# A change to a kernel

A Trainium2 kernel in raw Bass. Each change is traced through the code before it is run; then its result is given, and at the end why.

## The inputs

From the reference program:

~~~python
kernel_name = 'mk_decoder_postln_d1_seqx_r4_e5bc86'
~~~

The reference program's inputs, by name, type and shape:

~~~text
x: float32 [4, 512, 512]
ctx_1024: float32 [4, 512, 256]
L0_attn_wq: float32 [512, 2048]
L0_attn_wk: float32 [512, 2048]
L0_attn_wv: float32 [512, 2048]
L0_attn_conv_q_w: float32 [2048, 4]
L0_attn_conv_k_w: float32 [2048, 4]
L0_attn_conv_v_w: float32 [2048, 4]
L0_attn_A_log: float32 [16]
L0_attn_dt_bias: float32 [2048]
L0_attn_proxy_w: float32 [128, 128]
L0_attn_unc_w: float32 [512, 64]
L0_attn_head_embed: float32 [16, 4]
L0_attn_mlp_w1: float32 [8, 32]
L0_attn_mlp_b1: float32 [32]
L0_attn_mlp_w2: float32 [32, 32]
L0_attn_mlp_b2: float32 [32]
L0_attn_bb_w: float32 [32]
L0_attn_bb_b: float32 [1]
L0_attn_bd_w: float32 [32]
L0_attn_bd_b: float32 [1]
L0_attn_lam_w: float32 [32]
L0_attn_lam_b: float32 [1]
L0_attn_ab_w: float32 [32]
L0_attn_ab_b: float32 [1]
L0_attn_ad_w: float32 [32]
L0_attn_ad_b: float32 [1]
L0_attn_g1_w: float32 [512, 128]
L0_attn_g2_w: float32 [128, 2048]
L0_attn_g2_b: float32 [2048]
L0_attn_onorm_w: float32 [128]
L0_attn_wo: float32 [2048, 512]
L0_xattn_in_proj_w: float32 [512, 256]
L0_xattn_conv_w: float32 [512, 4]
L0_xattn_conv_b: float32 [512]
L0_xattn_x_proj_w: float32 [48, 512]
L0_xattn_dt_proj_w: float32 [512, 16]
L0_xattn_dt_proj_b: float32 [512]
L0_xattn_A_log: float32 [512, 16]
L0_xattn_D: float32 [512]
L0_ffn_Wg: float32 [1408, 512]
L0_ffn_Wu: float32 [1408, 512]
L0_ffn_Wd: float32 [512, 1408]
L0_ffn_Wr: float32 [8, 512]
L0_ffn_Ag: float32 [8, 16, 512]
L0_ffn_Bg: float32 [8, 1408, 16]
L0_ffn_Au: float32 [8, 16, 512]
L0_ffn_Bu: float32 [8, 1408, 16]
L0_ffn_Ad: float32 [8, 16, 1408]
L0_ffn_Bd: float32 [8, 512, 16]
~~~

## The kernel

This version passes the check below. Parts that the changes do not touch are left out, as marked.

~~~python
import math
from contextlib import ExitStack
import concourse.bass as bass
from concourse import mybir
F32 = mybir.dt.float32
I32 = mybir.dt.int32
ALU = mybir.AluOpType
ACT = mybir.ActivationFunctionType
AX_X = mybir.AxisListType.X
P = 128
B, T, D = 4, 512, 512
DC = D // P
TT = T // P
H = 16
BINS = 64
HID = 32
EPS = 1e-6
NORM_EPS = 1e-5
LEVELS = 7
DI, DS, DR, CTX = 512, 16, 16, 256
# ... lines 21 to 28 left out
P_K, P_V, P_Q = 0, 1, 2
SLOW, FAST = 0, 1
NEG_K, QUERY = 0, 1
PAIRS = 2 * TT
C_G2B, C_BIAS1, C_DECAY = 12, 13, 14
UNITS = H * B
FINE = 5
BW = 32
HB = BW // 2
# ... lines 38 to 41 left out
S_K, S_V, S_VH, S_ERR = range(4)
# ... lines 43 to 47 left out
def compact(ap, h):
    return ap.rearrange("p x (s h) -> p x s h", h=h)
def sums_of(level, rates=slice(0, 2)):
# ... lines 51 to 57 left out
    def has(self, ahead):
        return 0 <= self.n + ahead < UNITS
    def due(self, ahead, per, count):
        return per * (self.n + ahead) + count
    def head_due(self, ahead, per, count):
        return per * ((self.n + ahead) // B) + count
    def head(self, ahead):
        return (self.n + ahead) // B
    def batch(self, ahead):
        return (self.n + ahead) % B
    def ring(self, ahead, size):
        return (self.n + ahead) % size
def need(engine, semaphore, value):
    if value > 0:
        engine.wait_ge(semaphore, value)
# ... lines 73 to 75 left out
def attn_stage(nc, io):
    with ExitStack() as ctx:
        def sb(name, shape, dt=F32):
            return ctx.enter_context(nc.sbuf_tensor("a_" + name, shape, dt))
        spent = io.setdefault("spent", [])
        def sem(name):
            spent.append(ctx.enter_context(nc.semaphore("a_" + name)))
            return spent[-1]
        pb = ctx.enter_context(nc.psum_tensor("a_pb", [P, 8, 512], F32))
        sum_w = sb("sum_w", [P, P + SUMS])
# ... lines 86 to 97 stand in the diff
        w1_diag = sb("w1_diag", [TT * 4, P])
# ... lines 99 to 105 left out
        taps = sb("taps", [P, 3, 4])
# ... lines 107 to 109 left out
        acc = sb("acc", [P, 3, T])
# ... lines 111 to 114 left out
        junk = sb("junk", [P, 2, TT, P])
        gram = sb("gram", [P, TT, 2, BW])
        dots = sb("dots", [P, TT, 2])
        vvh = sb("vvh", [P, TT])
# ... lines 119 to 124 stand in the diff
        feats_t = sb("feats_t", [TT * 4, P])
# ... lines 126 to 138 left out
        nq = sb("nq", [P, 2, 2, 2, T])
        ks = sb("ks", [P, 2, 2, T])
        apt_fine = sb("apt_fine", [P, PAIRS, 2, BW])
        apt = sb("apt", [P, 2, PAIRS, P])
# ... lines 143 to 151 left out
        state = sb("state", [P, 2, P])
# ... lines 153 to 169 stand in the diff
        r_psum = pb[:, RU, 0:2 * P].rearrange("p (r t) -> p r t", r=2)
# ... lines 171 to 173 left out
        o_psum = r_psum[:, SLOW]
# ... lines 175 to 178 left out
        x_psum = pb[:, INV, PAIRS * HB:2 * PAIRS * HB].rearrange("p (i t) -> p i t", i=PAIRS)
# ... lines 180 to 192 left out
        def fine_psum(level):
            return pb[:, level % 2, 0:2 * PAIRS * HB].rearrange("p (i k t) -> p i k t", i=PAIRS, k=2)
        def lo_hi(pair):
            lo = slice(2 * BW * pair, 2 * BW * pair + BW)
            return lo, slice(lo.stop, lo.stop + BW)
        def block_of(g):
# ... lines 199 to 205 stand in the diff
            sem("v_turned"), sem("v_kept"), sem("vhat"), sem("v_squared"), sem("vh_squared"))
        err_ready, vvh_ready, err_squared = sem("err_ready"), sem("vvh_ready"), sem("err_squared")
        gram_sum, gram_kept, dots_ready = sem("gram_sum"), sem("gram_kept"), sem("dots_ready")
# ... lines 209 to 223 left out
        kt_sum, kt_ready, r_sum, r0_ready, r_ready = (
# ... lines 225 to 232 stand in the diff
        const_in, zeroed, soft, bias_sum, bias_kept = (
# ... lines 234 to 254 left out
        with nc.Block() as block:
            @block.sync
            def _(sp):
# ... lines 258 to 260 left out
                def slot(s):
# ... lines 262 to 295 left out
                        rows_of(R_QUERY, 48)
# ... lines 297 to 304 stand in the diff
                            sp.dma_start(g2[:], io["g2"][s.head(-3) + 1]).then_inc(g2_in, 16)
                    if s.has(3) and s.batch(3) == B - 1 and s.n + 3 < UNITS - 1:
                        for i, landed in ((P_K, wk_in), (P_V, wv_in)):
                            hold(projected, s.due(3, 3, i + 1))
                            sp.dma_start(w_qkv[:, i], io["w_qkv"][s.head(3) + 1][:, i]).then_inc(landed, 16)
                sp.dma_start(w_qkv[:, P_K], io["w_qkv"][0][:, P_K]).then_inc(wk_in, 16)
# ... lines 311 to 313 left out
                for dst, src in ((small[:], "small"), (sum_w[:], "sum_w"), (proxy[:], "proxy"), (eye[:], "eye"),
# ... lines 315 to 317 left out
                    sp.dma_start(dst, io[src]).then_inc(const_in, 16)
                sp.dma_start(w_qkv[:, P_Q], io["w_qkv"][0][:, P_Q]).then_inc(wq_in, 16)
# ... lines 320 to 322 left out
                over_units(slot)
# ... lines 324 to 330 stand in the diff
            @block.tensor
            def _(pe):
                def project(s, ahead, i, k):
                    b = s.batch(ahead)
# ... lines 335 to 440 left out
                def recur_odd(s, c):
                    m2, chunk = s.ring(-1, 2), slice(c * P, (c + 1) * P)
                    pe.wait_ge(u_ready, s.due(-1, TT, c + 1))
                    if c == 0:
                        pe.wait_ge(apt_spread, s.due(-1, 1, 1))
# ... lines 446 to 456 stand in the diff
                        pe.wait_ge(kt_ready, s.due(-1, TT - 1, c + 1))
                        need(pe, state_ready, s.due(-1, TT - 1, c))
                        for rate in (SLOW, FAST):
                            mm = nc.tensor.matmul(s_psum[:, rate], kt_sb[:, rate], u_sb[:, rate],
# ... lines 461 to 516 left out
                def gram_kq(s):
                    pe.wait_ge(silued, s.due(2, 3, P_Q + 1))
                    pe.wait_ge(vh_squared, s.due(2, 1, 1))
                    for t in range(TT):
                        for g in range(BLOCKS):
                            at = slice(t * P + g * BW, t * P + (g + 1) * BW)
                            mm = nc.tensor.matmul(gram_psum[block_of(g), t], kq[:, s.ring(2, 4), NEG_K, at],
# ... lines 524 to 535 stand in the diff
                    nc.tensor.matmul(rows_psum, vals[:].rearrange("p q c -> p (q c)"), sum_w[:],
                                     start=True, stop=True).then_inc(rows_sum, 1)
                def gate_logits(s):
                    pe.wait_ge(g2_in, s.head_due(-3, 16, 16))
                    if s.has(2):
                        pe.wait_ge(convolved, s.due(2, 3, P_Q + 1))
                    need(pe, gate_ready, s.due(-3, 1, 0))
                    b = s.batch(-3)
                    nc.tensor.matmul(pb[:, KQ_BANK], g2[:], g_t[:, b * T:(b + 1) * T],
# ... lines 545 to 552 stand in the diff
# ... lines 553 to 609 left out
                def slot(s):
# ... lines 611 to 629 left out
                    if late.has(0):
# ... lines 631 to 638 stand in the diff
                        project(late, 3, P_K, 0)
                    if s.n == UNITS + 1:
# ... lines 641 to 755 left out
            def _(act):
# ... lines 757 to 797 left out
                def scale_r0(s):
# ... lines 799 to 801 left out
                    for rate in (SLOW, FAST):
                        last = nc.scalar.activation(r_sb[:, rate], v_tok[:, s.ring(-1, 4), 0], ACT.Copy,
                                                    scale=beta_v[:, s.ring(-1, 4), rate, 0:1])
                    last.then_inc(r0_ready, 1)
                def copy_kt(s, c):
                    act.wait_ge(kt_sum, s.due(-1, TT - 1, c + 1))
                    need(act, s_sum, s.due(-1, TT - 1, c))
                    nc.scalar.copy(kt_sb[:], kt_psum).then_inc(kt_ready, 1)
                def hide_1(s):
                    if s.batch(1) == 0:
                        head_col(bias1, s, 1, C_BIAS1)
                    act.wait_ge(hid1_sum, s.due(1, 1, 1))
# ... lines 814 to 827 stand in the diff
                    nc.scalar.activation(hid2[:], hop, ACT.Silu, bias=small[:, 5:6]).then_inc(hid2_ready, 1)
                def tanh_t(s):
                    act.wait_ge(z_ready, s.due(1, 1, 1))
                    need(act, vals_ready, s.due(1, 1, 0))
                    nc.scalar.activation(t_out[:], z_out[:], ACT.Tanh, scale=0.5).then_inc(t_ready, 1)
# ... lines 833 to 878 left out
                def copy_ks(s):
                    need(act, kt_sum, s.due(-1, TT - 1, TT - 1))
                    act.wait_ge(silued, s.due(1, 3, P_K + 1))
                    odd = right(kq[:, s.ring(1, 4), NEG_K:NEG_K + 1], 1)
                    nc.scalar.copy(right(ks[:, s.ring(1, 2)], 1), spread(odd, [P, 2, T // 2, 1])).then_inc(ks_ready, 1)
                def log_err(s):
# ... lines 885 to 893 stand in the diff
                    lo, hi = lo_hi(0)
                    nc.scalar.copy(x_half[hi, :, lo], xy32_psum[hi])
# ... lines 896 to 908 left out
                def exp_e1(s):
                    act.wait_ge(rows_in, s.due(1, 48, 16))
                    need(act, nq_decayed, s.due(0, LEVELS, 1))
                    nc.scalar.activation(e1[:], rows[:, R_AMP:6], ACT.Exp, scale=decay[:]).then_inc(e1_ready, 1)
                def exp_tot(s):
                    if s.batch(1) == 0:
                        head_col(decay, s, 1, C_DECAY)
                    act.wait_ge(sums_in, s.due(1, 16, 16))
# ... lines 917 to 926 stand in the diff
                        last = nc.scalar.copy(y_inv[0:P // 2, s.ring(0, 2), pairs_of(rate), P // 2:P],
                                              y64_psum[half_of(rate)])
                    last.then_inc(y64_ready, 1)
                def copy_feats(s):
                    act.wait_ge(feats_sum, s.due(2, 1, 1))
                    need(act, hid1_sum, s.due(2, 1, 0))
                    nc.scalar.copy(feats_t[:], hop[0:TT * 4]).then_inc(feats_kept, 1)
                def ssm_first(step):
                    v_bank = pb[:, V_BANK]
                    if step < ET:
                        act.wait_ge(first_projected, step + 1)
                        nc.scalar.activation(first_tap[:, step], v_bank, ACT.Copy,
                                             scale=first_cols[:, step, 3:4]).then_inc(first_tapped, 1)
# ... lines 940 to 976 left out
                def slot(s):
# ... lines 978 to 1002 left out
                    if s.n == UNITS + 1:
                        ssm_first(FIRST_DBL)
                    if late.has(1):
                        tanh_t(late)
                    if late.has(-1):
                        copy_kt(late, 1)
                    if late.has(2):
# ... lines 1010 to 1012 left out
                    if s.n == UNITS + 1:
                        ssm_first(FIRST_DT)
                    if late.has(-1):
                        copy_u(late, 1)
                    if late.has(-2):
                        square_o(late)
                    if late.has(1):
                        copy_rows(late)
                    if late.has(-1):
# ... lines 1022 to 1034 left out
                    if s.n == UNITS + 1:
# ... lines 1036 to 1043 stand in the diff
                        copy_32(late)
# ... lines 1045 to 1068 left out
                    if late.has(0):
# ... lines 1070 to 1077 stand in the diff
                        ssm_first(FIRST_EXP)
# ... lines 1079 to 1104 left out
                    if s.has(2):
                        tap(s, 2, P_Q)
                    if s.n == UNITS - 1:
# ... lines 1108 to 1119 stand in the diff
                nc.scalar.activation(cols[:, 10], cols[:, 10], ACT.Ln, bias=1.0).then_inc(soft, 1)
# ... lines 1121 to 1123 left out
            def _(dve):
# ... lines 1125 to 1141 stand in the diff
                    dve.wait_ge(silued, s.due(1, 3, P_K + 1))
                    need(dve, kt_sum, s.due(-1, TT - 1, TT - 1))
                    even = left(kq[:, s.ring(1, 4), NEG_K:NEG_K + 1], 1)
                    nc.vector.tensor_tensor(left(ks[:, s.ring(1, 2)], 1), spread(even, [P, 2, T // 2, 1]),
                                            right(e1[:], 1), ALU.mult).then_inc(ks_decayed, 1)
                def decay_nq(s, level):
                    hs, n2 = 1 << level, s.ring(0, 2)
# ... lines 1149 to 1175 left out
                def keep(s, level):
# ... lines 1177 to 1185 left out
                    nc.vector.copy_predicated(
                        right(apt_fine[:].rearrange("p i k t -> p (i k) t"), hs),
                        spread(compact(mask_u[:, level:level + 1], hs), [P, 2 * PAIRS, HB // hs, hs]),
                        compact(src.rearrange("p i k t -> p (i k) t"), hs)).then_inc(kept, 1)
                def grow(s, level):
                    hs = 1 << level
                    dve.wait_ge(x_sum, s.due(0, FINE - 1, level))
# ... lines 1193 to 1200 stand in the diff
                    dve.wait_ge(vals_ready, s.due(0, 1, 1))
                    need(dve, apt_spread, s.due(-1, 1, 1))
                    dve.sem_inc(passed, 1)
                    nc.vector.copy_predicated(
                        apt_fine[:, :, QUERY], spread(eye_i[:].unsqueeze(1), [P, PAIRS, BW]),
                        spread(diag[:, s.ring(0, 2)].unsqueeze(2), [P, PAIRS, BW])).then_inc(diag_set, 1)
                def seed_y(s):
                    dve.wait_ge(y_reset, s.due(0, 1, 1))
# ... lines 1209 to 1217 stand in the diff
                    dve.wait_ge(s_sum, s.due(-1, TT - 1, c + 1))
# ... lines 1219 to 1247 left out
                def dot_vvh(s):
# ... lines 1249 to 1251 left out
                    for t in range(TT):
                        last = nc.vector.tensor_tensor_reduce(
# ... lines 1254 to 1277 stand in the diff
                    nc.vector.reciprocal(invs[:], dens[:]).then_inc(invs_ready, 1)
                def prepare_nq(s, kind):
                    free, count, landed = ((r_sum, TT - 1, 32), (o_sum, TT, 48))[kind]
                    dve.wait_ge(silued, s.due(1, 3, P_Q + 1))
                    dve.wait_ge(rows_in, s.due(1, 48, landed))
                    need(dve, free, s.due(-1, count, count))
                    part = nq[:, s.ring(1, 2), kind]
# ... lines 1285 to 1324 left out
                def slot(s):
# ... lines 1326 to 1331 left out
                        keep(late, 1)
# ... lines 1333 to 1339 stand in the diff
                    if s.n == UNITS:
# ... lines 1341 to 1348 left out
                        residual(late, 1)
# ... lines 1350 to 1355 stand in the diff
                    if late.has(2):
# ... lines 1357 to 1372 left out
                        gate_o(late)
# ... lines 1374 to 1379 stand in the diff
                    if late.has(0):
                        keep(late, 4)
# ... lines 1382 to 1394 stand in the diff
                        ssm_first(2)
                    if late.has(1):
# ... lines 1397 to 1402 stand in the diff
                        first_ks(late)
                    if late.has(1):
                        prepare_nq(late, QUERY)
# ... lines 1406 to 1412 stand in the diff
                        ssm_first(3)
                    if s.n == UNITS - 1:
# ... lines 1415 to 1426 left out
                for i in range(3):
                    nc.vector.tensor_copy(taps[:, i], head_cols[:, 0, 4 * i:4 * i + 4]).then_inc(taps_ready, 1)
                for src, dst in ((small[:, 6:11], cols[:, 5, 0:5]), (small[:, 11:16], b_out[:])):
                    for o, base, delta, op in ((0, 0, 1, ALU.subtract), (1, 0, 1, ALU.add),
# ... lines 1431 to 1437 stand in the diff
                dve.wait_ge(zeroed, 1)
                nc.vector.tensor_scalar(head_cols[:, 0:H, C_G2B], head_cols[:, 0:H, C_G2B], 0.5, None, ALU.mult)
# ... lines 1440 to 1445 left out
            def _(pool):
# ... lines 1447 to 1473 left out
                def norms_dens(s):
# ... lines 1475 to 1487 left out
                    pool.sem_inc(passed, 1)
# ... lines 1489 to 1491 left out
                    nc.gpsimd.tensor_scalar(dens[:, 2], dens[:, 2], EPS, None, ALU.add).then_inc(dens_ready, 1)
                    b = s.batch(2)
                    pool.wait_ge(ent_ready, 1 if s.n == -2 else 2)
# ... lines 1495 to 1500 stand in the diff
                    need(pool, o_sum, s.due(-2, TT, TT))
                    pool.sem_inc(passed, 1)
# ... lines 1503 to 1531 left out
                def reset_y(s):
                    if s.has(0):
                        pool.drain()
                        pool.wait_ge(xy32_sum, s.due(0, 1, 1))
                        pool.sem_inc(passed, 1)
                    nc.gpsimd.tensor_copy(y_fine[:], spread(eye[:].unsqueeze(1), [P, PAIRS, BW])).then_inc(y_reset, 1)
                def slot(s):
                    late = s.at(-1)
                    if late.has(1):
# ... lines 1541 to 1546 stand in the diff
# ... lines 1547 to 1549 left out
                    if late.has(1):
# ... lines 1551 to 1558 stand in the diff
                over_units(slot)
def norm_deviation(act, stats, eps_col, var_ready, dev_ready, due):
    act.wait_ge(var_ready, due)
    act.activation(stats[:, :, 6:7], stats[:, :, 7:8], ACT.Sqrt, bias=eps_col[:]).then_inc(dev_ready, 1)
# ... lines 1563 to 1575 left out
        last = dve.tensor_scalar(out[:, i], sums[:, i], stats[:, i, 8:9], stats[:, i, 6:7],
                                 ALU.subtract, ALU.mult)
    return last
def ssm_block_stage(nc, io):
    with ExitStack() as ctx:
        def sb(name, shape):
            return ctx.enter_context(nc.sbuf_tensor("m_" + name, shape, F32))
        def ps(name, shape):
            return ctx.enter_context(nc.psum_tensor("m_" + name, list(shape), F32))
        def sem(name):
            return ctx.enter_context(nc.semaphore("m_" + name))
        ROWS, LEAD = 3, 4
# ... lines 1588 to 1593 stand in the diff
# ... lines 1594 to 1596 left out
        cols = sb("cols", [P, ET, 4 + 1 + 1 + 1 + DS])
# ... lines 1598 to 1614 left out
        w_o = io["big"][:, 0:H * D].rearrange("p (h d) -> p h d", h=H)
        o_t = io["big"][:, H * D:].rearrange("p (q h t) -> p q h t", q=2, h=H)
# ... lines 1617 to 1627 left out
        MEAN, VAR, DEV, SHIFT = 8, 9, 10, 11
# ... lines 1629 to 1634 stand in the diff
        neg_a_ready = sem("neg_a_ready")
        projected = sem("projected")
        tapped = sem("tapped")
        convolved = sem("convolved")
# ... lines 1639 to 1698 left out
        with nc.Block() as block:
# ... lines 1700 to 1705 stand in the diff
                sp.dma_start(ident[:], io["ident"]).then_inc(weights, 16)
# ... lines 1707 to 1763 left out
            def _(pe):
# ... lines 1765 to 1794 left out
                def project(b, tt, head):
# ... lines 1796 to 1802 stand in the diff
                    mm = nc.tensor.matmul(p_o[:], o_t[:, q % 2, head], w_o[:, head], start=(head == 0), stop=(head == H - 1),
                                          skip_group_check=True)
                    if head == H - 1:
# ... lines 1806 to 1884 left out
            def _(act):
# ... lines 1886 to 1963 left out
                def decay(j):
# ... lines 1965 to 1969 left out
                    if row >= 2 and et == 0:
# ... lines 1971 to 1982 stand in the diff
# ... lines 1983 to 2181 left out
def mlp_stage(nc, io):
    with ExitStack() as ctx:
        def sb(name, shape, dt=F32):
            return ctx.enter_context(nc.sbuf_tensor("f_" + name, shape, dt))
        def sem(name):
            return ctx.enter_context(nc.semaphore("f_" + name))
        pb = ctx.enter_context(nc.psum_tensor("f_pb", [P, 8, 512], F32))
        ident, w_r, before = io["ident_sb"], io["w_r_sb"], io["before_sb"]
        eps_col = sb("eps_col", [P, 1])
# ... lines 2191 to 2205 left out
        gate = sb("gate", [P, 3, T])
# ... lines 2207 to 2256 left out
        stored = sem("stored")
# ... lines 2258 to 2480 left out
def layouts(inputs, np):
    a = {k.replace("L0_", ""): np.asarray(v) for k, v in inputs.items()}
    def pack(x):
        return np.ascontiguousarray(x)
# ... lines 2485 to 2487 left out
        return pack(np.kron(np.eye(TT, dtype=np.float32), x))
    ident = np.eye(P, dtype=np.float32)
# ... lines 2490 to 2504 left out
    out["w1_embed"] = pack(np.tile(a["attn_mlp_w1"][4:8], (1, B)))
    out["embed_t"] = pack(a["attn_head_embed"].T)
    out["small"] = pack(np.concatenate([
        np.tile(a["attn_mlp_w1"][0:4].T, (B, 1)),
# ... lines 2509 to 2517 stand in the diff
    out["w_qkv"] = pack(np.concatenate([heads, np.zeros_like(heads[:1])]))
    out["g2"] = pack(a["attn_g2_w"].reshape(P, H, P).transpose(1, 0, 2))
# ... lines 2520 to 2526 left out
    for level in range(FINE):
# ... lines 2528 to 2546 left out
    out["before"] = pack(np.tile(np.tril(np.ones((E, E), np.float32), -1)[None], (P, 1, 1)))
# ... lines 2548 to 2554 left out
    io = {n: nc.dram_tensor("in_" + n, a.shape, mybir.dt.from_np(a.dtype), kind="ExternalInput").ap()
          for n, a in arrays.items()}
# ... lines 2557 to 2559 left out
        io[name] = nc.dram_tensor(name, shape, F32, kind="Internal").ap()
# ... lines 2561 to 2574 left out
~~~

## The check

Each version is built for the chip and then run in the instruction-level simulator with its race detector on. The run must end, and the outputs must be finite and agree with the reference within bounds. A version can fail by a data race, a semaphore race, a deadlock, NaN or inf, wrong values, a read of memory that it has not written, or a refusal by the build. The simulator fills memory that was never written with NaN and refuses most reads of bytes that still belong to an earlier tile. The race detector takes semaphore waits and drains, with what follows from them, as order. Queue order serves between TensorE's matmuls and transposes, except in the row-tile case below; on another engine it does not order a compute instruction's write after an earlier compute instruction's read, whatever the distance. It also counts as data races, when nothing orders them, two engines on one PSUM bank and 32-partition quadrant, reads included; two matmuls from different row tiles of one tiling mode into one bank and quadrant; and two Pool instructions in which different Q7 cores both read or both write the same 16 partitions, the cores being counted from each operand's start partition. A wait on an engine's compute instruction covers its earlier compute instructions. Most reads of SBUF or PSUM bytes last written under another tensor's name are refused, padding included.

## Change 1, to the kernel above

~~~diff
--- before.py
+++ after.py
@@ -86,12 +86,9 @@
         ident = sum_w[:, 0:P]
         eye = sb("eye", [P, BW])
         eye_i = sb("eye_i", [P, BW], I32)
-        mean_w = sb("mean_w", [P, P])
-        eps_col = sb("eps_col", [P, 1])
-        onorm_half = sb("onorm_half", [P, 1])
         mask_u = sb("mask_u", [P, FINE, HB], I32)
         mask_l = sb("mask_l", [P, FINE, HB], I32)
-        small = sb("small", [P, 49])
+        small = sb("small", [P, 48])
         x_t = io["shared"]
         g_t = sb("g_t", [P, B * T])
         head_cols = sb("head_cols", [P, H + 1, 15])
@@ -119,6 +116,7 @@
         squares = sb("squares", [P, 4, TT])
         norms = sb("norms", [P, 4, TT])
         halves = sb("halves", [P, 4, TT])
+        minus_halves = sb("minus_halves", [P, TT])
         dens = sb("dens", [P, 3, TT])
         invs = sb("invs", [P, 3, TT])
         feats = sb("feats", [P, TT, 4])
@@ -153,17 +151,17 @@
         r_sb = sb("r_sb", [P, 2, P])
         u_sb = sb("u_sb", [P, 2, P])
         kt_sb = sb("kt_sb", [P, 2, P])
-        o_t = sb("o_t", [P, 4, T])
-        o_sq = sb("o_sq", [P, T])
-        logs_o = sb("logs_o", [P, T])
-        rroot_rows = sb("rroot_rows", [P, T])
+        o_tok = sb("o_tok", [P, 4, TT, P])
+        o_even = sb("o_even", [P, TT, P])
+        o_out = sb("o_out", [P, 2, T])
+        o_squares = sb("o_squares", [P, 3, TT])
         lgs = nq[:].rearrange("p n k r t -> p (n k r t)")[:, 0:3 * B * TT * BINS].rearrange("p (q i n) -> p q i n", q=3, n=BINS)
-        g1 = o_sq[:].rearrange("p (k c) -> p k c", k=DC)
-        unc = logs_o[:, 0:DC * BINS].rearrange("p (k n) -> p k n", k=DC)
-        w1_embed = logs_o[0:4, DC * BINS:DC * BINS + P]
-        embed_t = logs_o[0:4, DC * BINS + P:DC * BINS + P + H]
-        cols = rroot_rows[:, 0:12 * B * TT].rearrange("p (q i) -> p q i", q=12)
-        chunk_rows = rroot_rows[:, 12 * B * TT:12 * B * TT + TT]
+        g1 = o_even[:]
+        unc = o_out[:, 0, 0:DC * BINS].rearrange("p (k n) -> p k n", k=DC)
+        w1_embed = o_out[0:4, 0, DC * BINS:DC * BINS + P]
+        embed_t = o_out[0:4, 0, DC * BINS + P:DC * BINS + P + H]
+        cols = o_out[:, 1, 0:12 * B * TT].rearrange("p (q i) -> p q i", q=12)
+        chunk_rows = o_out[:, 1, 12 * B * TT:12 * B * TT + TT]
         gate = sb("gate", [P, T])
         KQ_BANK, V_BANK, INV, RU, KT_S, HOP = 2, 3, 4, 5, 6, 7
         v_psum = pb[:, V_BANK].rearrange("p (c t) -> p c t", c=TT)
@@ -199,7 +197,7 @@
             return slice(g * BW, (g + 1) * BW)
         wk_in, wv_in, wq_in, g2_in = sem("wk_in"), sem("wv_in"), sem("wq_in"), sem("g2_in")
         rows_out, rows_in, sums_in = sem("rows_out"), sem("rows_in"), sem("sums_in")
-        o_stored = (sem("o_stored0"), sem("o_stored1"), sem("o_stored2"), sem("o_stored3"))
+        o_stored = (sem("o_stored0"), sem("o_stored1"))
         projected = sem("projected")
         taps_ready, tapped, convolved, silued = sem("taps_ready"), sem("tapped"), sem("convolved"), sem("silued")
         v_turned, v_kept, vhat, v_squared, vh_squared = (
@@ -225,8 +223,9 @@
             sem("kt_sum"), sem("kt_ready"), sem("r_sum"), sem("r0_ready"), sem("r_ready"))
         u_sum, u_ready, o_sum, o_kept, s_sum, state_ready = (
             sem("u_sum"), sem("u_ready"), sem("o_sum"), sem("o_kept"), sem("s_sum"), sem("state_ready"))
-        o_squared, mean_sum, mean_logged, rroot_ready = (
-            sem("o_squared"), sem("mean_sum"), sem("mean_logged"), sem("rroot_ready"))
+        o_squared, rroot_ready, o_scaled, o_turned = (
+            sem("o_squared"), sem("rroot_ready"), sem("o_scaled"), sem("o_turned"))
+        tap_added, grown = sem("tap_added"), sem("grown")
         gate_sum, gate_ready, o_ready = sem("gate_sum"), sem("gate_ready"), sem("o_ready")
         cleared, passed = sem("cleared"), sem("passed")
         x_in = [sem(f"x_in{b}") for b in range(B)]
@@ -297,8 +296,8 @@
                     if s.has(-3):
                         hold(o_ready, s.due(-3, 1, 1))
                         b = s.batch(-3)
-                        sp.dma_start(io["attn_o"][s.head(-3)][:, b * T:(b + 1) * T], o_t[:, s.ring(-3, 4)]
-                                     ).then_inc(o_stored[s.ring(-3, 4)], 16)
+                        sp.dma_start(io["attn_o"][s.head(-3)][:, b * T:(b + 1) * T], o_out[:, s.ring(-3, 2)]
+                                     ).then_inc(o_stored[s.ring(-3, 2)], 16)
                         if b == B - 1 and s.n - 3 < UNITS - 1:
                             hold(gate_sum, s.due(-3, 1, 1))
                             hold(g2_in, s.head_due(-3, 16, 16))
@@ -324,7 +323,7 @@
                 sp.wait_ge(first_dbl_ready, 1)
                 sp.dma_start(io["ssm_bc"][0], first_dbl[DR:]).then_inc(first_dbl_stored, 16)
                 for stored in o_stored:
-                    sp.wait_ge(stored, 16 * UNITS // 4)
+                    sp.wait_ge(stored, 16 * UNITS // 2)
                 for landed in (wk_in, wv_in, wq_in):
                     sp.wait_ge(landed, 16 * H)
                 sp.wait_ge(first_dbl_stored, 16)
@@ -446,11 +445,11 @@
                         pe.wait_ge(kept_32, s.due(-1, 1, 1))
                         pe.wait_ge(kept_64, s.due(-1, 1, 1))
                     for rate in (SLOW, FAST):
-                        mm = nc.tensor.matmul(o_psum, u_sb[:, rate], apt[:, m2, rate * TT + c],
+                        mm = nc.tensor.matmul(o_psum, apt[:, m2, rate * TT + c], u_sb[:, rate],
                                               start=(rate == SLOW), stop=(rate == FAST and c == 0))
                     if c:
                         for rate in (SLOW, FAST):
-                            mm = nc.tensor.matmul(o_psum, state[:, rate], nq[:, m2, QUERY, rate, chunk],
+                            mm = nc.tensor.matmul(o_psum, nq[:, m2, QUERY, rate, chunk], state[:, rate],
                                                   start=False, stop=(rate == FAST))
                     mm.then_inc(o_sum, 1)
                     if c < TT - 1:
@@ -524,12 +523,14 @@
                                                   kq[:, s.ring(2, 4), :, at], start=True, stop=True,
                                                   tile_position=(0, g * BW))
                     mm.then_inc(gram_sum, 1)
-                def mean_square(s):
-                    pe.wait_ge(o_squared, s.due(-2, 1, 1))
+                def turn_o(s):
+                    pe.wait_ge(o_scaled, s.due(-3, 1, 1))
                     if s.has(1):
                         pe.wait_ge(z_ready, s.due(1, 1, 1))
                         pe.wait_ge(rows_kept, s.due(1, 1, 1))
-                    nc.tensor.matmul(pb[:, HOP], mean_w[:], o_sq[:], start=True, stop=True).then_inc(mean_sum, 1)
+                    for t in range(TT):
+                        mm = nc.tensor.transpose(pb[:, HOP, t * P:(t + 1) * P], o_even[:, t], ident)
+                    mm.then_inc(o_turned, 1)
                 def turn_rows(s):
                     pe.wait_ge(vals_ready, s.due(1, 1, 1))
                     need(pe, dots_ready, s.due(1, 1, 1))
@@ -545,8 +546,8 @@
                                      start=True, stop=True).then_inc(gate_sum, 1)
                 def turn_feats(s):
                     pe.wait_ge(feats_ready, s.due(2, 1, 1))
-                    if s.has(-2):
-                        pe.wait_ge(mean_logged, s.due(-2, 1, 1))
+                    if s.has(-3):
+                        pe.wait_ge(o_ready, s.due(-3, 1, 1))
                     nc.tensor.matmul(hop[0:TT * 4], feats[:].rearrange("p c f -> p (c f)"), ident,
                                      start=True, stop=True).then_inc(feats_sum, 1)
                 def hidden_1(s):
@@ -631,8 +632,8 @@
                         w_fine_sum(late, 2)
                     if late.has(-1):
                         recur_odd(late, 1)
-                    if late.has(-2):
-                        mean_square(late)
+                    if late.has(-3):
+                        turn_o(late)
                     if late.has(0):
                         products(late, 4)
                     if late.has(3):
@@ -814,14 +815,23 @@
                     need(act, hid2_sum, s.due(1, 1, 0))
                     nc.scalar.activation(hid1[:], hop, ACT.Silu, bias=bias1[:]).then_inc(hid1_ready, 1)
                 def square_o(s):
+                    act.drain()
                     act.wait_ge(o_kept, s.due(-2, TT, TT))
-                    need(act, mean_sum, s.due(-2, 1, 0))
-                    nc.scalar.activation(o_sq[:], o_t[:, s.ring(-2, 4)], ACT.Square).then_inc(o_squared, 1)
+                    need(act, rroot_ready, s.due(-2, 1, 0))
+                    for t in range(TT):
+                        last = nc.scalar.activation(junk[:, 0, t], o_tok[:, s.ring(-2, 4), t], ACT.Square,
+                                                    accum_out=o_squares[:, 0, t:t + 1])
+                    last.then_inc(o_squared, 1)
+                def scale_o(s):
+                    act.wait_ge(rroot_ready, s.due(-3, 1, 1))
+                    need(act, o_turned, s.due(-3, 1, 0))
+                    for t in range(TT):
+                        last = nc.scalar.activation(o_even[:, t], o_tok[:, s.ring(-3, 4), t], ACT.Copy,
+                                                    scale=o_squares[:, 2, t:t + 1])
+                    last.then_inc(o_scaled, 1)
                 def copy_o(s, c):
                     act.wait_ge(o_sum, s.due(-1, TT, c + 1))
-                    if c == 0 and s.has(-5):
-                        act.wait_ge(o_stored[s.ring(-1, 4)], stored_due(s))
-                    nc.scalar.copy(o_t[:, s.ring(-1, 4), c * P:(c + 1) * P], o_psum).then_inc(o_kept, 1)
+                    nc.scalar.copy(o_tok[:, s.ring(-1, 4), c], o_psum).then_inc(o_kept, 1)
                 def hide_2(s):
                     act.wait_ge(hid2_sum, s.due(1, 1, 1))
                     need(act, out_sum, s.due(1, 1, 0))
@@ -885,9 +895,6 @@
                     act.wait_ge(normed, s.due(2, 1, 1))
                     need(act, feats_sum, s.due(2, 1, 0))
                     nc.scalar.activation(feats[:, :, 3], norms[:, S_ERR], ACT.Ln, bias=1.0).then_inc(l1p_ready, 1)
-                def log_mean(s):
-                    act.wait_ge(mean_sum, s.due(-2, 1, 1))
-                    nc.scalar.activation(logs_o[:], pb[:, HOP], ACT.Ln, bias=eps_col[:]).then_inc(mean_logged, 1)
                 def copy_xy32(s):
                     act.wait_ge(xy32_sum, s.due(0, 1, 1))
                     need(act, w_sum, s.due(-1, 6, 6))
@@ -917,10 +924,6 @@
                     need(act, state_ready, s.due(-1, TT - 1, TT - 1))
                     nc.scalar.activation(tot[:, s.ring(1, 2)], amp_sums[:], ACT.Exp,
                                          scale=decay[:]).then_inc(tot_ready, 1)
-                def root_rows(s):
-                    act.drain()
-                    need(act, o_ready, s.due(-2, 1, 0))
-                    nc.scalar.activation(rroot_rows[:], logs_o[:], ACT.Exp, scale=-0.5).then_inc(rroot_ready, 1)
                 def copy_y64(s):
                     act.wait_ge(y64_sum, s.due(0, 1, 1))
                     for rate in (SLOW, FAST):
@@ -1036,8 +1039,8 @@
                         ssm_first(FIRST_DT + 1)
                     if late.has(-1):
                         copy_u(late, 2)
-                    if late.has(-2):
-                        log_mean(late)
+                    if late.has(-3):
+                        scale_o(late)
                     if late.has(-1):
                         copy_o(late, 2)
                     if late.has(0):
@@ -1070,8 +1073,6 @@
                         copy_64(late)
                     if s.has(-1):
                         scale_r0(s)
-                    if late.has(-2):
-                        root_rows(late)
                     if s.n == UNITS + 2:
                         ssm_first(FIRST_LN)
                     if s.n == UNITS + 1:
@@ -1108,12 +1109,10 @@
                         ssm_first(1)
                     if s.has(1):
                         hide_1(s)
-                def stored_due(s):
-                    return 16 * ((s.n - 5) // 4 + 1)
                 act.wait_ge(const_in, 16 * CONSTANTS)
-                nc.scalar.activation(cols[:, 8], small[:, 17:33], ACT.Exp)
-                nc.scalar.activation(cols[:, 9], small[:, 33:49], ACT.Relu)
-                nc.scalar.activation(cols[:, 10], small[:, 33:49], ACT.Abs)
+                nc.scalar.activation(cols[:, 8], small[:, 16:32], ACT.Exp)
+                nc.scalar.activation(cols[:, 9], small[:, 32:48], ACT.Relu)
+                nc.scalar.activation(cols[:, 10], small[:, 32:48], ACT.Abs)
                 act.drain()
                 nc.scalar.activation(cols[:, 10], cols[:, 10], ACT.Exp, scale=-1.0)
                 act.drain()
@@ -1125,17 +1124,17 @@
                 def load_taps(s, ahead, i):
                     nc.vector.tensor_copy(taps[:, i].unsqueeze(1), head_cols[:, bass.ds(s.head(ahead) + 1, 1), 4 * i:4 * i + 4]
                                           ).then_inc(taps_ready, 1)
-                def convolve(s, ahead, i):
-                    dve.wait_ge(tapped, s.due(ahead, 3, i + 1))
+                def convolve(s, ahead, i, d):
+                    if d == 1:
+                        dve.wait_ge(tapped, s.due(ahead, 3, i + 1))
+                    else:
+                        dve.wait_ge(tap_added, s.due(ahead, 6, 2 * i + d - 1))
                     src = pb[:, V_BANK if i == P_V else KQ_BANK]
-                    for d in range(1, 4):
-                        last = nc.vector.scalar_tensor_tensor(acc[:, i, d:T], src[:, 0:T - d], taps[:, i, 3 - d:4 - d],
-                                                              acc[:, i, d:T], ALU.mult, ALU.add)
-                        if d < 3:
-                            dve.drain()
-                    last.then_inc(convolved, 1)
-                    if s.batch(ahead) == B - 1:
-                        dve.drain()
+                    last = nc.vector.scalar_tensor_tensor(acc[:, i, d:T], src[:, 0:T - d], taps[:, i, 3 - d:4 - d],
+                                                          acc[:, i, d:T], ALU.mult, ALU.add)
+                    last.then_inc(convolved if d == 3 else tap_added, 1)
+                    if d == 3 and s.batch(ahead) == B - 1:
+                        dve.wait_ge(convolved, s.due(ahead, 3, i + 1))
                         load_taps(s, ahead, i)
                 def first_ks(s):
                     dve.wait_ge(e1_ready, s.due(1, 1, 1))
@@ -1193,8 +1192,9 @@
                     dve.sem_inc(passed, 1)
                     nc.vector.copy_predicated(
                         left(x_fine[:], hs), spread(compact(mask_l[:, level:level + 1], hs), [P, PAIRS, HB // hs, hs]),
-                        compact(x_psum, hs))
-                    dve.drain()
+                        compact(x_psum, hs)).then_inc(grown, 1)
+                def turn_x(s, level):
+                    dve.wait_ge(grown, s.due(0, FINE, level + 1))
                     nc.vector.transpose(y_fine[:].rearrange("p i t -> p (i t)"),
                                         x_fine[:].rearrange("p i t -> p (i t)")).then_inc(xy_ready, 1)
                 def set_diag(s):
@@ -1209,9 +1209,9 @@
                     dve.sem_inc(passed, 1)
                     nc.vector.copy_predicated(
                         right(y_fine[:], 1), spread(compact(mask_u[:, 0:1], 1), [P, PAIRS, HB, 1]),
-                        compact(fine_psum(0)[:, :, NEG_K], 1))
+                        compact(fine_psum(0)[:, :, NEG_K], 1)).then_inc(grown, 1)
                 def turn_x0(s):
-                    dve.drain()
+                    dve.wait_ge(grown, s.due(0, FINE, 1))
                     nc.vector.transpose(x_fine[:].rearrange("p i t -> p (i t)"),
                                         y_fine[:].rearrange("p i t -> p (i t)")).then_inc(xy_ready, 1)
                 def new_state(s, c):
@@ -1254,24 +1254,26 @@
                             junk[:, 1, t], v_tok[:, s.ring(2, 4), t], v_psum[:, t], 1.0, 0.0, ALU.mult, ALU.add,
                             vvh[:, t:t + 1])
                     last.then_inc(vvh_ready, 1)
-                def gram_dots(s):
+                def gram_pick(s):
                     dve.wait_ge(gram_sum, s.due(2, 1, 1))
+                    need(dve, dots_ready, s.due(2, 1, 0))
                     nc.vector.tensor_tensor(
                         gram[:].rearrange("p c k t -> p (c k) t"), gram_psum.rearrange("p c k t -> p (c k) t"),
                         spread(eye[:].unsqueeze(1), [P, 2 * TT, BW]), ALU.mult).then_inc(gram_kept, 1)
-                    dve.drain()
+                def gram_dots(s):
+                    dve.wait_ge(gram_kept, s.due(2, 1, 1))
                     need(dve, normed, s.due(2, 1, 0))
                     need(dve, vals_ready, s.due(2, 1, 0))
                     nc.vector.tensor_reduce(dots[:].rearrange("p c k -> p (c k)"),
                                             gram[:].rearrange("p c k t -> p (c k) t"), AX_X, ALU.add
                                             ).then_inc(dots_ready, 1)
                 def gate_o(s):
-                    dve.wait_ge(rroot_ready, s.due(-3, 1, 1))
-                    o = o_t[:, s.ring(-3, 4)]
-                    nc.vector.scalar_tensor_tensor(o, o, onorm_half[:], rroot_rows[:], ALU.mult, ALU.mult)
-                    dve.drain()
+                    dve.wait_ge(o_turned, s.due(-3, 1, 1))
                     dve.wait_ge(gate_ready, s.due(-3, 1, 1))
-                    nc.vector.scalar_tensor_tensor(o, gate[:], 1.0, o, ALU.add, ALU.mult).then_inc(o_ready, 1)
+                    if s.has(-5):
+                        dve.wait_ge(o_stored[s.ring(-3, 2)], 16 * ((s.n - 3) // 2))
+                    nc.vector.scalar_tensor_tensor(o_out[:, s.ring(-3, 2)], gate[:], 1.0, pb[:, HOP],
+                                                   ALU.add, ALU.mult).then_inc(o_ready, 1)
                 def invert(s):
                     dve.wait_ge(dens_ready, s.due(2, 1, 1))
                     need(dve, vals_ready, s.due(2, 1, 0))
@@ -1333,7 +1335,11 @@
                     if late.has(0):
                         decay_nq(late, 1)
                     if late.has(2):
-                        convolve(late, 2, P_Q)
+                        convolve(late, 2, P_Q, 1)
+                    if late.has(2):
+                        convolve(late, 2, P_Q, 2)
+                    if late.has(2):
+                        convolve(late, 2, P_Q, 3)
                     if s.n == -1:
                         lower(1)
                         sum_widths(1)
@@ -1350,6 +1356,8 @@
                     if late.has(0):
                         grow(late, 1)
                     if late.has(0):
+                        turn_x(late, 1)
+                    if late.has(0):
                         keep(late, 2)
                     if late.has(0):
                         decay_nq(late, 3)
@@ -1374,6 +1382,8 @@
                     if late.has(0):
                         grow(late, 2)
                     if late.has(0):
+                        turn_x(late, 2)
+                    if late.has(0):
                         decay_nq(late, 5)
                     if late.has(-1):
                         new_state(late, 2)
@@ -1382,13 +1392,21 @@
                     if late.has(-1):
                         residual(late, 3)
                     if late.has(2):
+                        gram_pick(late)
+                    if late.has(2):
                         gram_dots(late)
                     if late.has(0):
                         grow(late, 3)
+                    if late.has(0):
+                        turn_x(late, 3)
                     if s.has(0):
                         set_diag(s)
                     if late.has(3):
-                        convolve(late, 3, P_K)
+                        convolve(late, 3, P_K, 1)
+                    if late.has(3):
+                        convolve(late, 3, P_K, 2)
+                    if late.has(3):
+                        convolve(late, 3, P_K, 3)
                     if s.n == -1:
                         lower(2)
                     if s.n == UNITS:
@@ -1397,6 +1415,8 @@
                         prepare_nq(late, NEG_K)
                     if late.has(0):
                         grow(late, 4)
+                    if late.has(0):
+                        turn_x(late, 4)
                     if late.has(0):
                         decay_nq(late, 6)
                     if late.has(1):
@@ -1406,7 +1426,11 @@
                     if late.has(2):
                         invert(late)
                     if s.has(2):
-                        convolve(s, 2, P_V)
+                        convolve(s, 2, P_V, 1)
+                    if s.has(2):
+                        convolve(s, 2, P_V, 2)
+                    if s.has(2):
+                        convolve(s, 2, P_V, 3)
                     if s.n == -1:
                         sum_widths(2)
                     if s.n == UNITS:
@@ -1431,7 +1455,6 @@
                                                (3, 3, 4, ALU.subtract), (4, 3, 4, ALU.add)):
                         nc.vector.tensor_tensor(dst[:, o:o + 1], src[:, base:base + 1], src[:, delta:delta + 1], op)
                     nc.vector.tensor_copy(dst[:, 2:3], src[:, 2:3])
-                nc.vector.tensor_scalar(onorm_half[:], small[:, 16:17], 0.5, None, ALU.mult)
                 dve.drain()
                 nc.vector.tensor_tensor(wo_diag[:], spread(cols[:, 5, 0:5].unsqueeze(2), [P, 5, TT]),
                                         spread(chunk_rows.unsqueeze(1), [P, 5, TT]), ALU.mult)
@@ -1495,6 +1518,15 @@
                     need(pool, feats_sum, s.due(2, 1, 0))
                     pool.sem_inc(passed, 1)
                     nc.gpsimd.tensor_copy(feats[:, :, 0], ent[:, b * TT:(b + 1) * TT])
+                def root_o(s):
+                    pool.drain()
+                    pool.wait_ge(o_squared, s.due(-2, 1, 1))
+                    need(pool, o_scaled, s.due(-2, 1, 0))
+                    pool.sem_inc(passed, 1)
+                    nc.gpsimd.tensor_scalar(o_squares[:, 1], o_squares[:, 0], 1.0 / P, NORM_EPS, ALU.mult, ALU.add)
+                    pool.drain()
+                    nc.gpsimd.tensor_tensor(o_squares[:, 2], o_squares[:, 1], minus_halves[:], ALU.pow)
+                    pool.drain().then_inc(rroot_ready, 1)
                 def spread_apt(s):
                     pool.wait_ge(kept, s.due(0, FINE, FINE))
                     pool.wait_ge(diag_set, s.due(0, 1, 1))
@@ -1541,6 +1573,8 @@
                         gates_vals(late)
                     if late.has(0):
                         spread_apt(late)
+                    if late.has(-2):
+                        root_o(late)
                     if late.has(2):
                         norms_dens(late)
                     if late.has(0):
@@ -1551,8 +1585,7 @@
                         reset_y(late)
                 nc.gpsimd.memset(head_cols[:, H], 0.0)
                 nc.gpsimd.memset(head_cols[:, 0:H, 13:15], 0.0)
-                nc.gpsimd.memset(mean_w[:], 1.0 / P)
-                nc.gpsimd.memset(eps_col[:], NORM_EPS)
+                nc.gpsimd.memset(minus_halves[:], -0.5)
                 pool.drain().then_inc(zeroed, 1)
                 pool.wait_ge(const_in, 16 * CONSTANTS)
                 pool.wait_ge(cleared, 1)
@@ -1588,6 +1621,7 @@
         N = ET * DS
         ident, w_r, before = io["ident_sb"], io["w_r_sb"], io["before_sb"]
         eps_col = sb("eps_col", [P, 1])
+        onorm = sb("onorm", [P, 2])
         ctx_t = io["soon"][:, 0:4 * T].rearrange("p (q k t) -> p q k t", q=2, k=2)
         w_in = io["soon"][:, 4 * T:].rearrange("p (k d) -> p k d", k=2)
         x2_t_0 = io["soon"][:, 0:4 * T].rearrange("p (k t) -> p k t", k=DC)
@@ -1629,6 +1663,9 @@
         weights = sem("weights")
         cols_in = sem("cols_in")
         o_weights = sem("o_weights")
+        w_o_ready = sem("w_o_ready")
+        onorm_in = sem("onorm_in")
+        half_ready = sem("half_ready")
         ctx_in = [sem(f"ctx_in{i}") for i in range(2)]
         o_in = [sem(f"o_in{i}") for i in range(2)]
         x_in = sem("x_in")
@@ -1700,6 +1737,7 @@
             @block.sync
             def _(sp):
                 sp.dma_start(cols[:], io["ssm_cols"]).then_inc(cols_in, 16)
+                sp.dma_start(onorm[:, 0:1], io["onorm"]).then_inc(onorm_in, 16)
                 for q in range(ROWS):
                     sp.dma_start(b_rows[:, q], spread(io["ssm_bc"][0, q:q + 1], [P, T])).then_inc(b_in[q], 16)
                     sp.dma_start(c_rows[:, q], spread(io["ssm_bc"][0, DS + q:DS + q + 1], [P, T])).then_inc(c_in[q], 16)
@@ -1796,7 +1834,7 @@
                     q = b * TT + tt
                     if head == 0:
                         if q == 0:
-                            pe.wait_ge(o_weights, 16)
+                            pe.wait_ge(w_o_ready, 4)
                         pe.wait_ge(o_in[q % 2], 16 * (q // 2 + 1))
                         if q:
                             pe.wait_ge(o_added, q)
@@ -1971,12 +2009,22 @@
                         act.wait_ge(scanned, row - 1)
                     nc.scalar.activation(da[:, row % 2, et, 1:T], delta[:, b % 2, et, 1:T], ACT.Exp,
                                          scale=neg_a[:, et, n:n + 1]).then_inc(da_ready, 1)
+                def scale_w_o(part):
+                    if part == 0:
+                        act.wait_ge(onorm_in, 16)
+                        nc.scalar.activation(onorm[:, 1:2], onorm[:, 0:1], ACT.Copy, scale=0.5).then_inc(half_ready, 1)
+                        act.wait_ge(half_ready, 1)
+                        act.wait_ge(o_weights, 16)
+                    heads = slice(part * H // 4, (part + 1) * H // 4)
+                    nc.scalar.activation(w_o[:, heads], w_o[:, heads], ACT.Copy, scale=onorm[:, 1:2]).then_inc(w_o_ready, 1)
                 for j in range(LEAD):
                     decay(j)
                 for b in range(B):
                     for i in range(N):
                         if b * N + i + LEAD < B * N:
                             decay(b * N + i + LEAD)
+                        if b == 0 and 4 <= i < 12 and i % 2 == 0:
+                            scale_w_o((i - 4) // 2)
                         step = ahead(b, i, ACT_STEPS)
                         if step is not None:
                             prepare(b + 1, step)
@@ -2509,9 +2557,9 @@
         np.tile(np.stack([a["attn_mlp_b1"], a["attn_mlp_b2"]], 1), (B, 1)),
         np.tile(np.stack([a["attn_" + n + "_w"] for n in ("bb", "bd", "lam", "ab", "ad")], 1), (B, 1)),
         np.tile(np.stack([a["attn_" + n + "_b"] for n in ("bb", "bd", "lam", "ab", "ad")], 1), (P, 1)),
-        a["attn_onorm_w"][:, None],
         np.tile(a["attn_A_log"][None, :], (P, 1)),
         a["attn_dt_bias"].reshape(H, P).T], axis=1))
+    out["onorm"] = pack(a["attn_onorm_w"][:, None])
     taps = [a["attn_conv_" + n + "_w"].reshape(H, P, 4) for n in "kvq"]
     out["head_cols"] = pack(np.concatenate(taps + [a["attn_g2_b"].reshape(H, P, 1)], axis=2).transpose(1, 0, 2))
     heads = np.stack([a["attn_w" + n].reshape(DC, P, H, P).transpose(2, 1, 0, 3) for n in "kvq"], axis=2)
~~~

### Trace

1. The diff, in order.
- Buffers: `mean_w`, `eps_col`, `onorm_half`, `o_t`, `o_sq`, `logs_o`, `rroot_rows` go; `small` loses a column. `minus_halves`, `o_tok`, `o_even`, `o_out`, `o_squares` come. Setup views move to `o_even` and `o_out`.
- Semaphores: `mean_sum`, `mean_logged` go; `o_scaled`, `o_turned`, `tap_added`, `grown` come; `o_stored` has 2 members.
- SP: stores from `o_out[:, s.ring(-3, 2)]`, final count `16 * UNITS // 2`.
- PE: `o_psum` operands swapped; `mean_square` (-2) becomes `turn_o` (-3) in bank HOP; `turn_feats` waits `o_ready`.
- ACT: `square_o` per chunk into `junk[:, 0]`; `scale_o` replaces `log_mean`; `copy_o` writes `o_tok`; `root_rows` goes.
- DVE: `convolve`, `grow`, `gram_dots` split, drains replaced by waits; `gate_o` reads HOP.
- Pool: `root_o`, `minus_halves`.
- SSM stage: `onorm` load, `scale_w_o`, PE wait `w_o_ready`.
- `layouts`: `small` repacked, `onorm` added.

2. Space. Removed per partition: 512 + 4 + 4 + 4 + 8192 + 3·2048 = 14860 bytes. Added: `o_tok` 8192, `o_even` 2048, `o_out` 4096, `o_squares` 48, `minus_halves` 16 = 14400. The attention stage shrinks, so this closes there.

3. Overlays. `unc` takes columns 0:256 of `o_out[:, 0]`, `w1_embed` 256:384, `embed_t` 384:400; `cols` takes 0:192 of `o_out[:, 1]`, `chunk_rows` 192:196. None overlap. `g1` is [P, 4, 128], as before. Their first overwrite comes with unit 0 at offset -3, later than the old writes at -2. No new early overwrite is visible.

4. Swapped matmuls. A matmul gives lhsT.T @ rhs. `matmul(o_psum, apt[...], u_sb[...])` gives [token, value dim]; `matmul(o_psum, nq[:, m2, QUERY, rate, chunk], state[:, rate])` gives the same layout. Both accumulate with the former flags. `accum_out` then sums over the free dim, now the value dim, so `1.0 / P` is the mean, and `ALU.pow` with -0.5 is the reciprocal root. The values agree.

5. `o_tok` reuse. Can `copy_o` overwrite a slot still being read? At late n it writes slot (n-1)%4, last used by unit n-5, which `scale_o` read at late n-2. `square_o` at late n-1 has `act.drain()` between. For n = 5: unit 4 in slot 0, unit 0 read at late 3, drain at late 4. Closed.

6. `o_squares`. `square_o` needs `rroot_ready >= n-2`, so Pool has read column 0 of unit n-3. `root_o` needs `o_scaled >= n-2`, so column 2 of unit n-3 has been read. Each protects its buffer.

7. The `turn_o` handshake on both queues, for late n = 3, where `late.has(-3)`, `late.has(-2)` and `late.has(-1)` all hold. PE's printed sequence:
`recur_odd(late, 1)`
`turn_o(late)`
`products(late, 4)`.
`turn_o` starts with `pe.wait_ge(o_scaled, s.due(-3, 1, 1))`, which is 1·0+1 = 1. The only increment of `o_scaled` is the last activation of `scale_o`; late 3 is the first with `late.has(-3)`, so the value is 0 until ACT reaches it in this slot.

8. ACT's sequence in that slot: `copy_kt(late, 1)`, `copy_u(late, 1)`, `square_o(late)`, `copy_rows(late)`, ..., `copy_u(late, 2)`, then `scale_o(late)`. Does `copy_u(late, 2)` depend on PE work behind `turn_o`? The body of `copy_u` is left out, but the names and printed waits define its place: `recur_odd` chunk c waits `u_ready` for `s.due(-1, TT, c + 1)`, and u for each of the TT chunks is a copy of a PE sum, `u_sum`.

9. Where can PE form the chunk 2 u sum? Chunk 2 of unit 2 needs the residual against the state after chunk 1. That state comes from `new_state(s, 1)`, which waits `s_sum >= s.due(-1, TT - 1, 2)` = 3·2+2 = 8. The increment to 8 comes from the `s_psum` matmuls at the end of `recur_odd(late, 1)`, just before `turn_o`. Nothing stands between the two calls. So the residual and u sum of chunk 2 cannot have been issued on PE ahead of `turn_o`; they follow it.

10. Does the former arrangement contradict that reading? Formerly `mean_square` at the same PE place waited `o_squared`, produced by ACT after `copy_u(late, 1)` and before `copy_u(late, 2)`. That closes: `copy_u(late, 1)` also feeds `recur_odd(late, 1)`. `log_mean`, behind `copy_u(late, 2)`, only consumed a PE result. Now the producer for PE stands at the consumer's place. The relation of the two queues has been reversed.

11. The cycle: PE in `turn_o` waits for `o_scaled` 1; ACT must finish `copy_u(late, 2)` before `scale_o`; that copy waits for the chunk 2 sum; its matmul is behind `turn_o` on PE. The Trainium skill's PSUM page says MATMULs start and complete in program order and the ScalarE queue is strict FIFO, so neither side can go around. Could another unit's increment release PE? Units 0, 1, 2 are scaled at late 3, 4, 5; none earlier. The cycle stands on every schedule.

12. HOP bank. `gate_o` waits `o_turned` before reading, and `turn_feats` waits `o_ready` for `s.due(-3, 1, 1)` before overwriting. `gate_ready` is waited for too. The bank is handed over properly if reached.

13. `o_out` ring: `gate_o` for unit u waits `16 * (u // 2)` on `o_stored[u % 2]`; unit 2 waits 16, unit 3 waits 16, unit 63 waits 496. The former stores of that half number exactly u//2. The final 16·32 = 512 matches.

14. DVE counters. `tap_added` for K: d=2 waits 6u+1, d=3 waits 6u+2; V 6u+3, 6u+4; Q 6u+5, 6u+6. Execution per slot is Q of n+1, K of n+2, V of n+2, monotone. `grown`: seed gives 5u+1, levels 1 to 4 give up to 5u+5, matching FINE = 5.

15. SSM stage. `scale_w_o` runs at i = 4, 6, 8, 10 in batch 0, parts 0 to 3, four heads each; `w_o_ready` reaches 4, as PE waits. The 0.5·onorm factor is per partition of `w_o`, the head's value dim, replacing `onorm_half`. `half_ready` orders the in-engine read. The `small` columns shift from 17 to 16 consistently.

16. Weighing: arithmetic, space and counters hold. The certain finding is the PE–ACT cycle of steps 7 to 11, met at the first slot with `late.has(-3)`. The bodies of `copy_u` and the even recurrence are left out, which leaves small doubt, but the chunk recurrence forces their order. The forecast is that the run stalls at unit 0's `turn_o` before any output.

Verdict before the run: it deadlocks (chance of passing: 8 in 100).

### Result

The version deadlocked.

~~~text
DeadlockException: Deadlock detected!
simulate(): machine quiescent with 7 timeline(s) still parked — deadlock:
  Core 0: PE waits for ACT, ACT waits for PE.
  Core 0: PE is stuck at I-5147 (EventSemaphore, just before kernel.py:532): a_o_scaled (Sem177) is 0 and must be >= 1. ACT I-47799 (Activation, kernel.py:829) would add 1, but comes 13 instructions after I-47782, where ACT is stuck; 63 more instructions would add to it.
  Core 0: ACT is stuck at I-47782 (EventSemaphore, just before kernel.py:810): a_kt_sum (Sem164) is 8 and must be >= 9. PE I-5193 (Matmult, kernel.py:418) would add 1, but comes 42 instructions after I-5147, where PE is stuck; 183 more instructions would add to it.
  Core 0: DVE is stuck at I-58425 (TensorTensor, kernel.py:1168): a_product (Sem146) is 25 and must be >= 26. PE I-5185 (Matmult, kernel.py:376) would add 1, but comes 37 instructions after I-5147, where PE is stuck; 422 more instructions would add to it.
  Core 0: PL is stuck at I-67778 (EventSemaphore, just before kernel.py:1538): a_kept (Sem147) is 19 and must be >= 20. DVE I-58448 (CopyPredicated, kernel.py:1185) would add 1, but comes 16 instructions after I-58425, where DVE is stuck; 300 more instructions would add to it.
  Core 0: SP is stuck at I-250 (EventSemaphore, just before kernel.py:299): a_o_ready (Sem183) is 0 and must be >= 1. DVE I-58433 (TensorScalarPtr, kernel.py:1275) would add 1, but comes 6 instructions after I-58425, where DVE is stuck; 63 more instructions would add to it.
~~~

## Trying a fix

Steps 7 to 11 found this cycle: PE at `a_o_scaled` 0 of 1 is `turn_o` at late 3. ACT stops slightly earlier than named: `a_kt_sum` 8 of 9 is `copy_kt` for chunk 2, 3·2+2+1. `scale_o` must precede it on ACT.

~~~diff
--- before.py
+++ after.py
@@ -526,4 +526,5 @@
                 def turn_o(s):
                     pe.wait_ge(o_scaled, s.due(-3, 1, 1))
+                    need(pe, o_ready, s.due(-3, 1, 0))
                     if s.has(1):
                         pe.wait_ge(z_ready, s.due(1, 1, 1))
@@ -1020,4 +1021,6 @@
                     if late.has(-2):
                         square_o(late)
+                    if late.has(-3):
+                        scale_o(late)
                     if late.has(1):
                         copy_rows(late)
@@ -1040,6 +1043,4 @@
                     if late.has(-1):
                         copy_u(late, 2)
-                    if late.has(-3):
-                        scale_o(late)
                     if late.has(-1):
                         copy_o(late, 2)
~~~

`scale_o` now needs only `rroot_ready` n-2, which `square_o` already awaits, and the previous slot's `o_turned`. The added `o_ready` wait keeps `turn_o` behind the last `gate_o` read of HOP when `turn_feats` no longer runs; that `gate_o` lies a slot back, so no cycle follows. Remaining risks: the unprinted place of `turn_feats`, other users of `junk[:, 0]`, and later-stage faults the deadlock hid. A pass is somewhat likelier than not. Chance of passing: 66 in 100.

The patched version passed the check.

The pass confirms that the cycle is gone; the patched version was not run on a chip. Moving `scale_o` cures the fault and keeps the change. The added `o_ready` wait was not tested alone; it repeats `turn_feats`'s wait where that call runs, and at the tail another order may lie in left-out lines. That `scale_o` must precede `copy_kt` for chunk 2 holds while `turn_o` keeps its place on PE. By the same rule a place directly before `copy_kt(late, 1)` should break the cycle too.

## Why change 1 failed

The rule is that a producer on one in-order queue may not stand behind a wait that needs work behind its consumer on the other. It follows from the queue order that the trace cites. Before the change `mean_square` waited only for `square_o` among ACT's o-norm steps, which came early enough; `log_mean`, at the later place, was not waited for there. A chip would hang too (not run).

The trace in hindsight. The forecast was right. Steps 7 to 11 decided it. The call of `copy_kt` for c = 2, where ACT stopped, is in left-out lines. Steps 8 and 9 inferred the unprinted `copy_u` body.

Step 10, "only consumed a PE result", is false: `log_mean` also gave `mean_logged`, for which `turn_feats` waited.

Step 12, "The bank is handed over properly", may be false at the tail (not run). For unit 63, late n = 66, no `turn_feats` or recurrence in the printed lines orders `turn_o` after unit 62's `gate_o` read. The patched version adds `need(pe, o_ready, s.due(-3, 1, 0))`, which does.

To carry over. When an in-order engine gets a new wait, find its producer's place on the other in-order queue, and check every wait ahead of that producer for one that needs work behind the new wait. If a bank's reuse is guarded by another call's wait, check the last slots, where that call no longer runs.
